# A change to a kernel

A Trainium2 kernel in raw Bass. Each change is traced through the code before it is run; then its result is given, and at the end why.

## The inputs

The reference program's inputs, by name, type and shape:

~~~text
x: float32 [16, 128, 256]
ctx_1024: float32 [16, 128, 256]
L0_attn_Wq: float32 [256, 1024]
L0_attn_Wk: float32 [256, 1024]
L0_attn_Wv: float32 [256, 1024]
L0_attn_Wg: float32 [256, 1024]
L0_attn_Wo: float32 [1024, 256]
L0_xattn_W: float32 [256, 256]
L0_ffn_gate_w: float32 [8, 256]
L0_ffn_down_w: float32 [8, 64, 256]
L0_ffn_down_b: float32 [8, 64]
L0_ffn_up_w: float32 [8, 256, 64]
L0_ffn_up_b: float32 [8, 256]
~~~

## The kernel

This version passes the check below. Parts that the changes do not touch are left out, as marked.

~~~python
from contextlib import ExitStack
import numpy as np
import concourse.bass as bass
from concourse import mybir
P = 128
F32 = mybir.dt.float32
F32R = mybir.dt.float32r
I32 = mybir.dt.int32
U32 = mybir.dt.uint32
ALU = mybir.AluOpType
ACT = mybir.ActivationFunctionType
AX = mybir.AxisListType.X
LN_EPS = 1e-5
NORM_EPS = 1e-12
TOPW_EPS = 1e-8
LEVELS = 7
BLOCK = 32
OUTER = LEVELS - 1
INNER = 5
def shape_constants(sequences):
    ident = np.eye(P, dtype=np.float32)
    s = np.arange(P)[:, None] % BLOCK
# ... lines 23 to 25 left out
    owned = np.stack([np.tile(m, (1, sequences)) for m in owned], axis=1).astype(np.float32)
    experts = np.broadcast_to(np.arange(8, dtype=np.float32), (P, 8)).copy()
    return ident, owned, experts
def decoder_kernel(nc, x, ctx, ctxT, wq, wk, wv, wg, wo, xwT, gateT, downT, down_b, up, up_b,
                   ident_c, owned_c, experts_c, out):
    B, T, D = x.shape
    H = wq.shape[1] // P
    KC = D // P
    GB = 4
    NG = B // GB
    N = GB * T
    E = gateT.shape[1]
    EJ = downT.shape[1] // P
    assert T == P and D == 256 and N == 512 and E == 8
    with ExitStack() as stack:
        def sb(name, shape, dt=F32):
            return stack.enter_context(nc.sbuf_tensor(name, shape, dt))
        def bank(name):
            return stack.enter_context(nc.psum_tensor(name, [P, 512], F32))
        def sem(name):
            return stack.enter_context(nc.semaphore(name))
        HI, LO = 0, 1
# ... lines 48 to 56 left out
        ident = sb("ident", [P, P])
        N_IN = GB * BLOCK
# ... lines 59 to 74 left out
        alpha = sb("alpha", [P, 2, N])
# ... lines 76 to 89 left out
        x_mid = sb("x_mid", [P, GB, D])
        xnT2 = sb("xnT2", [P, KC, N])
# ... lines 92 to 94 left out
        probs = sb("probs", [P, GB, T])
        prob_sum = sb("prob_sum", [P, GB])
        prob_rsum = sb("prob_rsum", [P, GB])
        probsT = sb("probsT", [P, GB, T])
# ... lines 99 to 110 left out
        weight_col = sb("weight_col", [P, EJ, GB])
        weightT = sb("weightT", [E, GB, T])
        hidden = sb("hidden", [P, EJ, N])
# ... lines 114 to 129 left out
        tail_mm = (sem("tail_mm0"), sem("tail_mm1"))
        tail_free = (sem("tail_free0"), sem("tail_free1"))
# ... lines 132 to 137 left out
        ln_stat, ln_var, ln_out = sem("ln_stat"), sem("ln_var"), sem("ln_out")
        ln_rstd, rnorm_set, x_res_set = sem("ln_rstd"), sem("rnorm_set"), sem("x_res_set")
        row_stat, max_set, pooled_set, gate_max_set, logits_set, small, weighted = (
            sem(n) for n in ("row_stat", "max_set", "pooled_set", "gate_max_set", "logits_set", "small", "weighted"))
        (XT0, XT1, WO0, WO1, X2T0, X2T1, SCORES, PT, AV0, AV1, X3T0, X3T1,
         GATE, H0, H1, H2, H3, WT, UP0, UP1, KEY0, KEY1) = range(22)
        def fills(i, f):
            if isinstance(i, int) and i == 0:
                return 0 if f <= XT1 else 1
            return 11 * i - 9 + f // 2 - (1 if isinstance(i, int) and i == NG else 0)
        def norms_done(i, k):
            if isinstance(i, int) and i == 0:
                return 0
            return 3 * i - 2 + k - (1 if isinstance(i, int) and i == NG else 0)
        def positive(engine, s, value):
            if not isinstance(value, int) or value > 0:
                engine.wait_ge(s, value)
        def view(tensor, start, dims):
            whole = tensor[:]
            return bass.AP(whole.tensor, whole.offset + start, [list(whole.ap[0])] + dims)
        N_W, N_C = 16 * 7, 16 * 3
        block = stack.enter_context(nc.Block())
        @block.sync
        def _(sp):
# ... lines 162 to 170 left out
            for dst, src in ((ident, ident_c), (owned, owned_c), (experts, experts_c)):
                sp.dma_start(dst[:], src).then_inc(c_in, 16)
            for dst, src, s in ((stage_g, wg, wg_in), (stage_q, wq, wq_in), (stage_k, wk, wk_in), (stage_v, wv, wv_in)):
                sp.dma_start(dst.rearrange("p (c n) -> p c n", c=KC), src.rearrange("(c p) n -> p c n", p=P)).then_inc(s, 16)
# ... lines 175 to 189 left out
            def body(i, last):
                sp.wait_ge(tail_mm[1], fills(i, XT1))
                load_ctxT(i)
                if not last:
                    sp.wait_ge(x_res_set, i + 1)
                    sp.wait_ge(ln_out, norms_done(i, 0) + 1)
                    load_x(i + 1)
                sp.wait_ge(tail_mm[1], fills(i, AV1) + 1)
                load_ctx(i)
                store(i)
# ... lines 200 to 205 left out
        def _(pool):
# ... lines 207 to 211 left out
            def ln_power(i, k):
                pool.wait_ge(ln_var, norms_done(i, k) + 1)
                positive(pool, ln_out, norms_done(i, k))
                nc.gpsimd.tensor_tensor(rstd[:], var_eps[:], neg_half[:, 0:GB], ALU.pow).then_inc(ln_rstd, 1)
# ... lines 216 to 222 left out
            def reciprocal_norms(n, par):
# ... lines 224 to 227 left out
                nc.gpsimd.tensor_tensor(rnorm[:, par].rearrange("p a b -> p (a b)"),
                                        norm_sq[:].rearrange("p a b -> p (a b)"), neg_half[:],
                                        ALU.pow).then_inc(rnorm_set, 1)
            def q_decayed(n, par):
                pool.wait_ge(q_set, n + 1)
                pool.wait_ge(alpha_set, n + 1)
                if not (isinstance(n, int) and n < 2):
                    pool.wait_ge(level_mm, LEVELS * (n - 1))
                nc.gpsimd.tensor_tensor(qk_dec[:, par, 0], q_raw[:, par], alpha[:, par], ALU.mult).then_inc(level0_set, 1)
            def v_scaled(i, h):
                n, par = i * H + h, h % 2
                pool.wait_ge(v_raw_set, i * H + h // 2 * 2 + 2)
                pool.wait_ge(rnorm_set, n + 1)
                if not (isinstance(n, int) and n < 2):
                    pool.wait_ge(o_mm, n - 1)
                nc.gpsimd.tensor_tensor(v_sb[:, par], v_raw[:, h // 2 % 2, :, par],
                                        rnorm[:, par, 1].unsqueeze(2).broadcast_to([P, GB, P]),
                                        ALU.mult).then_inc(v_set, 1)
            def body(i, tail):
                ln_power(i, 0)
                q_decayed(i * H, 0)
                reciprocal_norms(i * H, 0)
                v_scaled(i, 0)
                keep_x(i)
                for h in range(H):
                    if tail and h == 0:
                        ln_power(i, 1)
                    if tail and h == 3:
                        ln_power(i, 2)
                    if h < H - 1:
                        q_decayed(i * H + h + 1, (h + 1) % 2)
                        reciprocal_norms(i * H + h + 1, (h + 1) % 2)
                        v_scaled(i, h + 1)
            body(0, False)
            with pool.Fori(1, NG) as i:
                body(i, True)
            ln_power(NG, 1)
            ln_power(NG, 2)
        @block.scalar
        def _(act):
            def head_in(n, par):
                act.wait_ge(g_mm, n + 1)
                if not (isinstance(n, int) and n < 2):
                    act.wait_ge(level_mm, LEVELS * (n - 1))
                nc.scalar.activation(alpha[:, par], bank_gv[:], ACT.Sigmoid).then_inc(alpha_set, 1)
                act.wait_ge(q_mm, n + 1)
                nc.scalar.copy(q_raw[:, par], bank_q[:]).then_inc(q_set, 1)
                act.wait_ge(k_mm, n + 1)
                nc.scalar.copy(qk_dec[:, par, 1], bank_k[:]).then_inc(k_set, 1)
            def v_out(i, m):
                pair, half = m // 2, m % 2
                act.wait_ge(v_mm, i * H + m + 1)
                positive(act, v_set, i * H + 2 * pair - 2)
                nc.scalar.copy(v_raw[:, pair % 2, 2 * half:2 * half + 2],
                               bank_gv[:].rearrange("p (b h v) -> p b h v", b=2, h=2)).then_inc(v_raw_set, 1)
            def oT_out(n, h):
                act.wait_ge(oT_mm, n + 1)
                nc.scalar.copy(oT_sb[:, h], bank_o[:]).then_inc(oT_set, 1)
            def expand(n):
                positive(act, o_mm, n)
                act.wait_ge(level_mm, LEVELS * (n + 1))
                near = bank_q[:, 0:GB * BLOCK].rearrange("p (b t) -> p b t", b=GB)
                far = bank_q[:, GB * BLOCK:3 * GB * BLOCK].rearrange("p (b t) -> p b t", b=GB)
# ... lines 291 to 297 left out
                last.then_inc(attnT_set, 1)
            def tail_to(dst, i, f):
                act.wait_ge(tail_mm[f % 2], fills(i, f) + 1)
                nc.scalar.copy(dst, tails[f % 2][:]).then_inc(tail_free[f % 2], 1)
            def gelu(i, f):
                j = f - H0
                act.wait_ge(tail_mm[f % 2], fills(i, f) + 1)
                nc.scalar.activation(hidden[:, j], tails[f % 2][:], ACT.Gelu,
                                     bias=downb_sb[:, j:j + 1]).then_inc(tail_free[f % 2], 1)
            def tail_first(i, s):
                if s == 1:
                    tail_to(xnT2[:, 0], i, X2T0)
                    tail_to(xnT2[:, 1], i, X2T1)
                if s == 2:
                    tail_to(probsT[:].rearrange("p b t -> p (b t)"), i, PT)
                if s == 4:
                    tail_to(xnT2[:, 0], i, X3T0)
                    tail_to(xnT2[:, 1], i, X3T1)
                if s == 6:
                    gelu(i, H3)
            def tail_middle(i, s):
                if s == 1:
                    act.wait_ge(max_set, i)
                    for b in range(GB):
                        last = nc.scalar.activation(probs[:, b], tail0[:, T * b:T * b + T], ACT.Exp,
                                                    bias=neg_max[:, b:b + 1], accum_out=prob_sum[:, b:b + 1])
                    last.then_inc(tail_free[0], 1)
                if s == 5:
                    act.wait_ge(logits_set, i)
                    nc.scalar.activation(gate_exp[:], logits[:], ACT.Exp).then_inc(gate_exp_set, 1)
                    gelu(i, H0)
            def tail_last(i, s):
                if s == 5:
                    gelu(i, H1)
                    gelu(i, H2)
            def split_weights(k):
                act.wait_ge((wg_in, wq_in, wk_in, wv_in)[k], 16)
                parts, whole = staged[k]
                nc.scalar.copy(parts[:, HI].rearrange("p c n -> p (c n)"), whole).then_inc(w_hi, 1)
            def body(i, tail, first=False):
                if first:
                    split_weights(0)
                for c in range(KC):
                    act.wait_ge(tail_mm[c], fills(i, XT0 + c) + 1)
                    nc.scalar.copy(xnT[:, HI, c], tails[c][:]).then_inc(xT_hi, 1)
                if first:
                    for k in range(1, 4):
                        split_weights(k)
                head_in(i * H, 0)
                v_out(i, 0)
                v_out(i, 1)
                if tail:
                    oT_out(i * H - 1, H - 1)
                for h in range(H):
                    n = i * H + h
                    if tail:
                        tail_first(i, h)
                    if h < H - 1:
                        head_in(n + 1, (h + 1) % 2)
                    if tail:
                        tail_middle(i, h)
                    if h + 2 < H:
                        v_out(i, h + 2)
                    expand(n)
                    if h > 0:
                        oT_out(n - 1, h - 1)
                    if tail:
                        tail_last(i, h)
                for c in range(KC):
                    tail_to(projT[:, c].rearrange("p b t -> p (b t)"), i, KEY0 + c)
            act.wait_ge(consts_set, 1)
# ... lines 369 to 371 left out
                body(i, True)
            oT_out(NG * H - 1, H - 1)
            for s in range(H):
                tail_first(NG, s)
                tail_middle(NG, s)
                tail_last(NG, s)
        @block.vector
        def _(dve):
            def wait_first(s, value):
                dve.wait_ge(s, value)
                nc.vector.memset(scratch[:], 0.0)
            def ln_stats(i, k, src):
                for b in range(GB):
                    last = nc.vector.bn_stats(stats[:, b], src[:, b])
                last.then_inc(ln_stat, 1)
            def ln_variance(i, k):
                base = norms_done(i, k)
                wait_first(ln_stat, 2 * base + 1)
                for b in range(GB):
                    last = nc.vector.bn_aggr(mean_var[:, b], stats[:, b])
                last.then_inc(ln_stat, 1)
                dve.wait_ge(ln_stat, 2 * base + 2)
                nc.vector.tensor_scalar(var_eps[:], mean_var[:, :, 1], LN_EPS, None, ALU.add).then_inc(ln_var, 1)
            def ln_normalize(i, k, src):
                dve.wait_ge(ln_rstd, norms_done(i, k) + 1)
                if k > 0:
                    f = (None, XT1, X2T1)[k]
                    if not (isinstance(i, int) and i == NG and k == 1):
                        dve.wait_ge(tail_mm[1], fills(i, f) + 1)
                for b in range(GB):
                    last = nc.vector.tensor_scalar(xn[:, b], src[:, b], mean_var[:, b, 0:1], rstd[:, b:b + 1],
                                                   ALU.subtract, ALU.mult)
                last.then_inc(ln_out, 1)
# ... lines 405 to 419 left out
            def mask(n, half):
                slots = slice(0, 4) if half == 0 else slice(4, 6)
                of_bank = (bank_lo, bank_hi)[half][:, 0:(4 if half == 0 else 2) * N_IN]
                dve.wait_ge(level_mm, LEVELS * n + (3 if half == 0 else 5))
                nc.vector.tensor_tensor(by_level[:, slots].rearrange("p l b t -> p l (b t)"),
                                        of_bank.rearrange("p (l m) -> p l m", m=N_IN),
                                        owned[:, slots], ALU.mult).then_inc(masked, 1)
                if half == 1:
                    dve.wait_ge(masked, 2 * n + 2)
                    positive(dve, attnT_set, n)
                    nc.vector.tensor_reduce(blocks[:].rearrange("p b t -> p (b t)"),
                                            by_level[:].rearrange("p l b t -> p (b t) l"), AX,
                                            ALU.add).then_inc(blocks_set, 1)
            def squares_in(n):
                dve.wait_ge(norm_mm, n + 1)
                positive(dve, rnorm_set, n)
                nc.vector.tensor_tensor(self_diag[:].rearrange("p (a b) t -> p a (b t)", a=2),
                                        bank_k[:, 0:2 * N_IN].rearrange("p (a m) -> p a m", a=2),
                                        owned[:, 0:1].broadcast_to([P, 2, N_IN]), ALU.mult).then_inc(self_set, 1)
                dve.wait_ge(self_set, 2 * n + 1)
                nc.vector.tensor_reduce(self_sq[:], self_diag[:], AX, ALU.add).then_inc(self_set, 1)
                dve.wait_ge(self_set, 2 * n + 2)
                nc.vector.tensor_scalar(norm_sq[:].rearrange("p a b -> p (a b)"), self_sq[:],
                                        NORM_EPS * NORM_EPS, None, ALU.max).then_inc(norm_sq_set, 1)
            def o_scaled(n, par):
                dve.wait_ge(o_mm, n + 1)
                positive(dve, oT_mm, n)
                nc.vector.tensor_tensor(o_sb[:], bank_o[:].rearrange("p (b v) -> p b v", b=GB),
                                        rnorm[:, par, 0].unsqueeze(2).broadcast_to([P, GB, P]),
                                        ALU.mult).then_inc(o_set, 1)
            SMALL = 11
            def softmaxed_gate(i, part):
                count = [SMALL * (i - 1) + (0, 5, 9)[part]]
                def link(ins, plain=False):
                    ins.then_inc(small, 1)
                    count[0] = count[0] + 1
                    (wait_first if plain else dve.wait_ge)(small, count[0])
                def wide(a):
                    return a.unsqueeze(2).broadcast_to([P, GB, E])
# ... lines 459 to 494 left out
            def cross_residual(i, f):
                dve.wait_ge(tail_mm[f % 2], fills(i, f) + 1)
                for m in range(2):
                    b = 2 * (f - AV0) + m
                    ins = nc.vector.scalar_tensor_tensor(
                        out=x_mid[:, b], in0=tails[f % 2][:, D * m:D * m + D], scalar=prob_rsum[:, b:b + 1],
                        in1=x_mid[:, b], op0=ALU.mult, op1=ALU.add)
                ins.then_inc(tail_free[f % 2], 1)
            def last_residual(i, f):
                dve.wait_ge(out_free, 16 * i)
                k = f - UP0
                dve.wait_ge(tail_mm[k], fills(i, f) + 1)
                nc.vector.tensor_tensor(out_sb[:, 2 * k:2 * k + 2],
                                        tails[k][:].rearrange("p (b d) -> p b d", b=2),
                                        x_mid[:, 2 * k:2 * k + 2], ALU.add).then_inc(tail_free[k], 1)
            def weigh(i, j):
                dve.wait_ge(tail_free[(H0 + j) % 2], fills(i, H0 + j) + 1)
                hj = hidden[:, j].rearrange("p (b t) -> p b t", b=GB)
                nc.vector.tensor_tensor(hj, hj, weight_col[:, j].unsqueeze(2).broadcast_to([P, GB, T]),
                                        ALU.mult).then_inc(weighted, 1)
            def tail_part(i, s, slot):
                at = (s, slot)
                if at == (0, 2):
                    for f in (WO0, WO1):
                        dve.wait_ge(tail_free[f % 2], fills(i, f) + 1)
                    ln_stats(i, 1, x_mid)
                if at == (0, 3):
                    ln_variance(i, 1)
                if at == (0, 5):
                    ln_normalize(i, 1, x_mid)
                if at == (1, 5):
                    dve.wait_ge(tail_mm[0], fills(i, SCORES) + 1)
                    nc.vector.tensor_reduce(row_max[:], tail0[:].rearrange("p (b t) -> p b t", b=GB), AX,
                                            ALU.max).then_inc(row_stat, 1)
                    dve.wait_ge(row_stat, 2 * (i - 1) + 1)
                    nc.vector.tensor_scalar(neg_max[:], row_max[:], -1.0, None, ALU.mult).then_inc(max_set, 1)
                if at == (2, 2):
                    dve.wait_ge(tail_free[0], fills(i, SCORES) + 1)
                    nc.vector.reciprocal(prob_rsum[:], prob_sum[:]).then_inc(row_stat, 1)
                if at == (2, 5):
                    dve.wait_ge(row_stat, 2 * (i - 1) + 2)
                    cross_residual(i, AV0)
                if at == (2, 6):
                    cross_residual(i, AV1)
                if at == (3, 1):
                    for f in (AV0, AV1):
                        dve.wait_ge(tail_free[f % 2], fills(i, f) + 1)
                    ln_stats(i, 2, x_mid)
                if at == (3, 2):
                    ln_variance(i, 2)
                if at == (3, 4):
                    ln_normalize(i, 2, x_mid)
                if s == 4 and slot in (2, 3):
                    c = slot - 2
                    dve.wait_ge(tail_free[c], fills(i, X3T0 + c) + 1)
                    nc.vector.tensor_reduce(pooled[:, GB * c:GB * c + GB],
                                            xnT2[:, c].rearrange("p (b t) -> p b t", b=GB), AX,
                                            ALU.add).then_inc(pooled_set, 1)
                if at == (5, 1):
                    dve.wait_ge(tail_mm[0], fills(i, GATE) + 1)
                    nc.vector.tensor_scalar(logits[:].rearrange("p b e -> p (b e)"), tail0[:, 0:GB * E], 1.0 / T, None,
                                            ALU.mult).then_inc(tail_free[0], 1)
                    dve.wait_ge(tail_free[0], fills(i, GATE) + 1)
                    nc.vector.tensor_reduce(gate_max[:], logits[:], AX, ALU.max).then_inc(gate_max_set, 1)
                    dve.wait_ge(gate_max_set, i)
                    nc.vector.tensor_tensor(logits[:], logits[:], gate_max[:].unsqueeze(2).broadcast_to([P, GB, E]),
                                            ALU.subtract).then_inc(logits_set, 1)
                if s == 5 and slot in (4, 5, 6):
                    softmaxed_gate(i, slot - 4)
                if s == 6 and slot in (1, 2, 3, 4):
                    weigh(i, slot - 1)
                if at == (7, 0):
                    dve.wait_ge(tail_mm[1], fills(i, WT) + 1)
                    nc.vector.tensor_copy(weightT[:].rearrange("e b t -> e (b t)"), tail1[0:E, :]).then_inc(tail_free[1], 1)
                if at == (7, 3):
                    last_residual(i, UP0)
                if at == (7, 5):
                    last_residual(i, UP1)
            def split_weights(k):
                dve.wait_ge(w_hi, k + 1)
                parts, whole = staged[k]
                upper = parts[:, HI].bitcast(F32).rearrange("p c n -> p (c n)")
                nc.vector.tensor_tensor(parts[:, LO].rearrange("p c n -> p (c n)"), whole, upper,
                                        ALU.subtract).then_inc(w_split, 1)
            def body(i, tail, first=False):
                dve.wait_ge(x_in, 16 * (i + 1))
                ln_stats(i, 0, x_next)
                ln_variance(i, 0)
                ln_normalize(i, 0, x_next)
                for c in range(KC):
                    dve.wait_ge(xT_hi, KC * i + c + 1)
                    nc.vector.tensor_tensor(xnT[:, LO, c], tails[c][:], xnT[:, HI, c].bitcast(F32),
                                            ALU.subtract).then_inc(tail_free[c], 1)
                if first:
                    for k in range(4):
                        split_weights(k)
                if tail:
                    o_scaled(i * H - 1, (H - 1) % 2)
                squares_in(i * H)
                if tail:
                    residual(i)
                for h in range(H):
                    n, par, more = i * H + h, h % 2, h < H - 1
                    if tail:
                        tail_part(i, h, 0)
                    for l in range(1, LEVELS):
                        decay(n, par, l)
                        if l == 3:
                            mask(n, 0)
                        if l == 4 and h > 0:
                            o_scaled(n - 1, 1 - par)
                        if l == 5 and more:
                            squares_in(n + 1)
                        if l == 6:
                            mask(n, 1)
                        if tail:
                            tail_part(i, h, l)
            dve.wait_ge(c_in, N_C)
            body(0, False, first=True)
# ... lines 614 to 621 left out
        def _(pe):
            mm = nc.tensor.matmul
            PARTS = ((HI, HI), (HI, LO), (LO, HI))
# ... lines 625 to 630 left out
            def project_g(i, h):
                n = i * H + h
                positive(pe, v_raw_set, n + (1 if h > 0 else 0))
                project(wg_sb, bank_gv, h).then_inc(g_mm, 1)
            def project_q(n, h):
                positive(pe, attnT_set, n - (1 if h > 0 else 0))
                project(wq_sb, bank_q, h).then_inc(q_mm, 1)
            def project_k(n, h):
                positive(pe, norm_sq_set, n)
                project(wk_sb, bank_k, h).then_inc(k_mm, 1)
            def project_v(i, m):
                pair, half = m // 2, m % 2
                if m != 1:
                    pe.wait_ge(alpha_set, i * H + max(m, 1))
                else:
                    pe.wait_ge(v_raw_set, i * H + 1)
                for k in range(2):
                    b = 2 * half + k
                    for c in range(KC):
                        for part, (a, w) in enumerate(PARTS):
                            last = mm(bank_gv[:, 2 * P * k:2 * P * k + 2 * P], xnT[:, a, c, T * b:T * b + T],
                                      wv_sb[:, w, c, 2 * P * pair:2 * P * pair + 2 * P],
                                      start=(c == 0 and part == 0), stop=(c == KC - 1 and part == 2))
                last.then_inc(v_mm, 1)
            def norms(n, par):
                pe.wait_ge(q_set, n + 1)
                pe.wait_ge(k_set, n + 1)
                block_products(bank_k, 0, q_raw[:, par], q_raw[:, par])
                block_products(bank_k, 1, qk_dec[:, par, 1], qk_dec[:, par, 1]).then_inc(norm_mm, 1)
# ... lines 660 to 692 left out
            def attend(n, par):
                positive(pe, oT_set, n)
                pe.wait_ge(attnT_set, n + 1)
                pe.wait_ge(v_set, n + 1)
                for b in range(GB):
                    last = mm(bank_o[:, P * b:P * b + P], attnT[:, b], v_sb[:, par, b], start=True, stop=True)
                last.then_inc(o_mm, 1)
            def attend_transposed(n):
                pe.wait_ge(o_set, n + 1)
                for b in range(GB):
                    last = nc.tensor.transpose(bank_o[:, P * b:P * b + P], o_sb[:, b], ident[:])
                last.then_inc(oT_mm, 1)
            def fill(i, f):
                positive(pe, tail_free[f % 2], fills(i, f))
                return tails[f % 2]
            def transposed(i, f0):
                for c in range(KC):
                    dst = fill(i, f0 + c)
                    for b in range(GB):
                        last = nc.tensor.transpose(dst[:, T * b:T * b + T], xn[:, b, P * c:P * c + P], ident[:])
                    last.then_inc(tail_mm[(f0 + c) % 2], 1)
# ... lines 714 to 722 left out
            def output_projection(i):
                pe.wait_ge(oT_set, H * i)
                for f in (WO0, WO1):
                    dst = fill(i, f)
                    for m in range(2):
                        b = 2 * (f - WO0) + m
                        for h in range(H):
                            last = mm(dst[:, D * m:D * m + D], oT_sb[:, h, T * b:T * b + T], wo_sb[:, h],
                                      start=(h == 0), stop=(h == H - 1))
                    last.then_inc(tail_mm[f % 2], 1)
            def up_projection(i, b):
                k, m = b // 2, b % 2
                dst = tails[k]
                if m == 0:
                    pe.wait_ge(weighted, EJ * i)
                    pe.wait_ge(tail_free[1], fills(i, WT) + 1)
                    fill(i, UP0 + k)
                for j in range(EJ):
                    mm(dst[:, D * m:D * m + D], hidden[:, j, T * b:T * b + T], up_sb[:, j],
                       start=(j == 0), stop=False)
                last = mm(dst[:, D * m:D * m + D], weightT[:, b], upb_sb[:], start=False, stop=True)
                if m == 1:
                    last.then_inc(tail_mm[k], 1)
            def tail_middle(i, s):
                if s == 1:
                    pe.wait_ge(tail_free[0], fills(i, X2T0) + 1)
                    pe.wait_ge(tail_free[1], fills(i, X2T1) + 1)
                    dst = fill(i, SCORES)
                    for b in range(GB):
                        for c in range(KC):
                            last = mm(dst[:, T * b:T * b + T], xnT2[:, c, T * b:T * b + T], projT[:, c, b],
                                      start=(c == 0), stop=(c == KC - 1))
                    last.then_inc(tail_mm[0], 1)
                if s == 2:
                    pe.wait_ge(tail_free[1], fills(i, PT) + 1)
                    pe.wait_ge(ctx_in, 16 * i)
                    for f in (AV0, AV1):
                        dst = fill(i, f)
                        for m in range(2):
                            b = 2 * (f - AV0) + m
                            last = mm(dst[:, D * m:D * m + D], probsT[:, b], ctx_sb[:, b], start=True, stop=True)
                        last.then_inc(tail_mm[f % 2], 1)
            def tail_last(i, s):
                if s == 0 or s == 3:
                    pe.wait_ge(ln_out, norms_done(i, 1 if s == 0 else 2) + 1)
                    transposed(i, X2T0 if s == 0 else X3T0)
                if s == 1:
                    pe.wait_ge(tail_free[0], fills(i, SCORES) + 1)
                    dst = fill(i, PT)
                    for b in range(GB):
                        last = nc.tensor.transpose(dst[:, T * b:T * b + T], probs[:, b], ident[:])
                    last.then_inc(tail_mm[1], 1)
                if s == 4:
                    pe.wait_ge(pooled_set, KC * i)
                    dst = fill(i, GATE)
                    for b in range(GB):
                        for c in range(KC):
                            last = mm(dst[:, E * b:E * b + E],
                                      pooled[:, GB * c + b:GB * c + b + 1].broadcast_to([P, P]), gate_sb[:, c],
                                      start=(c == 0), stop=(c == KC - 1))
                    last.then_inc(tail_mm[0], 1)
                if s == 4 or s == 5:
                    for f in (H0,) if s == 4 else (H1, H2, H3):
                        j = f - H0
                        dst = fill(i, f)
                        for c in range(KC):
                            last = mm(dst[:], down_sb[:, c, P * j:P * j + P], xnT2[:, c], start=(c == 0),
                                      stop=(c == KC - 1))
                        last.then_inc(tail_mm[f % 2], 1)
                if s == 6:
                    pe.wait_ge(small, 11 * i)
                    dst = fill(i, WT)
                    for b in range(GB):
                        last = nc.tensor.transpose(dst[0:E, T * b:T * b + T], weight[:, b], ident[:])
                    last.then_inc(tail_mm[1], 1)
            def body(i, tail, first=False):
                n = i * H
                pe.wait_ge(ln_out, norms_done(i, 0) + 1)
                transposed(i, XT0)
                if tail:
                    attend(n - 1, (H - 1) % 2)
                pe.wait_ge(tail_free[1], fills(i, XT1) + 1)
                pe.wait_ge(tail_free[0], fills(i, XT0) + 1)
                if first:
                    pe.wait_ge(w_split, 1)
# ... lines 808 to 823 left out
                for h in range(H):
                    n, par, more = i * H + h, h % 2, h < H - 1
                    up = tail and not more
                    level(n, par, 0, more)
                    if more:
                        project_g(i, h + 1)
                    if up:
                        up_projection(i, 0)
                    level(n, par, 1, more)
                    if more:
                        project_q(n + 1, h + 1)
                    if up:
                        up_projection(i, 1)
                    level(n, par, 2, more)
                    if more:
                        project_k(n + 1, h + 1)
                    if up:
                        up_projection(i, 2)
                    level(n, par, 3, more)
                    if h > 0:
                        attend(n - 1, 1 - par)
                    if tail:
                        tail_middle(i, h)
                    level(n, par, 4, more)
                    if more:
                        norms(n + 1, 1 - par)
                    if up:
                        up_projection(i, 3)
                    level(n, par, 5, more)
                    if h + 2 < H:
                        project_v(i, h + 2)
                    level(n, par, 6, more)
                    if h > 0:
                        attend_transposed(n - 1)
                    if tail:
                        tail_last(i, h)
                if first:
                    pe.wait_ge(w_in, N_W)
                cross_keys(i)
# ... lines 863 to 868 left out
            attend_transposed(NG * H - 1)
            output_projection(NG)
            for s in range(H):
                tail_middle(NG, s)
                tail_last(NG, s)
            for b in range(GB):
                up_projection(NG, b)
def kernel(x, ctx_1024, L0_attn_Wq, L0_attn_Wk, L0_attn_Wv, L0_attn_Wg, L0_attn_Wo, L0_xattn_W,
# ... lines 877 to 879 left out
    E, BN, D = L0_ffn_down_w.shape
    ident, owned, experts = shape_constants(4)
# ... lines 882 to 896 left out
    args = [nc.dram_tensor(name, a.shape, mybir.dt.from_np(a.dtype), kind="ExternalInput").ap()
            for name, a in arrays.items()]
    out = nc.dram_tensor("out_dram", x.shape, F32, kind="ExternalOutput").ap()
# ... lines 900 to 903 left out
~~~

## The check

Each version is built for the chip and then run in the instruction-level simulator with its race detector on. The run must end, and the outputs must be finite and agree with the reference within bounds. A version can fail by a data race, a semaphore race, a deadlock, NaN or inf, wrong values, a read of memory that it has not written, or a refusal by the build. The simulator fills memory that was never written with NaN and refuses most reads of bytes that still belong to an earlier tile.

## Change 1, to the kernel above

~~~diff
--- before.py
+++ after.py
@@ -155,6 +155,7 @@
         def view(tensor, start, dims):
             whole = tensor[:]
             return bass.AP(whole.tensor, whole.offset + start, [list(whole.ap[0])] + dims)
+        SMALL = 11
         N_W, N_C = 16 * 7, 16 * 3
         block = stack.enter_context(nc.Block())
         @block.sync
@@ -243,6 +244,12 @@
                 nc.gpsimd.tensor_tensor(v_sb[:, par], v_raw[:, h // 2 % 2, :, par],
                                         rnorm[:, par, 1].unsqueeze(2).broadcast_to([P, GB, P]),
                                         ALU.mult).then_inc(v_set, 1)
+            def weigh(i, j):
+                pool.wait_ge(tail_free[(H0 + j) % 2], fills(i, H0 + j) + 1)
+                pool.wait_ge(small, SMALL * i)
+                hj = hidden[:, j].rearrange("p (b t) -> p b t", b=GB)
+                nc.gpsimd.tensor_tensor(hj, hj, weight_col[:, j].unsqueeze(2).broadcast_to([P, GB, T]),
+                                        ALU.mult).then_inc(weighted, 1)
             def body(i, tail):
                 ln_power(i, 0)
                 q_decayed(i * H, 0)
@@ -250,30 +257,40 @@
                 v_scaled(i, 0)
                 keep_x(i)
                 for h in range(H):
+                    if h < H - 1:
+                        q_decayed(i * H + h + 1, (h + 1) % 2)
                     if tail and h == 0:
                         ln_power(i, 1)
                     if tail and h == 3:
                         ln_power(i, 2)
                     if h < H - 1:
-                        q_decayed(i * H + h + 1, (h + 1) % 2)
                         reciprocal_norms(i * H + h + 1, (h + 1) % 2)
                         v_scaled(i, h + 1)
+                    if tail and h == 6:
+                        for j in range(EJ):
+                            weigh(i, j)
             body(0, False)
             with pool.Fori(1, NG) as i:
                 body(i, True)
             ln_power(NG, 1)
             ln_power(NG, 2)
+            for j in range(EJ):
+                weigh(NG, j)
         @block.scalar
         def _(act):
-            def head_in(n, par):
+            def head_in(n, par, hook):
+                hook("first")
                 act.wait_ge(g_mm, n + 1)
                 if not (isinstance(n, int) and n < 2):
                     act.wait_ge(level_mm, LEVELS * (n - 1))
                 nc.scalar.activation(alpha[:, par], bank_gv[:], ACT.Sigmoid).then_inc(alpha_set, 1)
+                hook("alpha")
                 act.wait_ge(q_mm, n + 1)
                 nc.scalar.copy(q_raw[:, par], bank_q[:]).then_inc(q_set, 1)
+                hook("q")
                 act.wait_ge(k_mm, n + 1)
                 nc.scalar.copy(qk_dec[:, par, 1], bank_k[:]).then_inc(k_set, 1)
+                hook("k")
             def v_out(i, m):
                 pair, half = m // 2, m % 2
                 act.wait_ge(v_mm, i * H + m + 1)
@@ -304,32 +321,31 @@
                 act.wait_ge(tail_mm[f % 2], fills(i, f) + 1)
                 nc.scalar.activation(hidden[:, j], tails[f % 2][:], ACT.Gelu,
                                      bias=downb_sb[:, j:j + 1]).then_inc(tail_free[f % 2], 1)
-            def tail_first(i, s):
-                if s == 1:
+            def tail_part(i, s, place):
+                at = (s, place)
+                if at == (1, "alpha"):
                     tail_to(xnT2[:, 0], i, X2T0)
                     tail_to(xnT2[:, 1], i, X2T1)
-                if s == 2:
-                    tail_to(probsT[:].rearrange("p b t -> p (b t)"), i, PT)
-                if s == 4:
-                    tail_to(xnT2[:, 0], i, X3T0)
-                    tail_to(xnT2[:, 1], i, X3T1)
-                if s == 6:
-                    gelu(i, H3)
-            def tail_middle(i, s):
-                if s == 1:
+                if at == (2, "first"):
                     act.wait_ge(max_set, i)
                     for b in range(GB):
                         last = nc.scalar.activation(probs[:, b], tail0[:, T * b:T * b + T], ACT.Exp,
                                                     bias=neg_max[:, b:b + 1], accum_out=prob_sum[:, b:b + 1])
                     last.then_inc(tail_free[0], 1)
-                if s == 5:
+                if at == (2, "q"):
+                    tail_to(probsT[:].rearrange("p b t -> p (b t)"), i, PT)
+                if at == (4, "alpha"):
+                    tail_to(xnT2[:, 0], i, X3T0)
+                    tail_to(xnT2[:, 1], i, X3T1)
+                if at == (5, "k"):
                     act.wait_ge(logits_set, i)
                     nc.scalar.activation(gate_exp[:], logits[:], ACT.Exp).then_inc(gate_exp_set, 1)
                     gelu(i, H0)
-            def tail_last(i, s):
-                if s == 5:
+                if at == (5, "last"):
                     gelu(i, H1)
                     gelu(i, H2)
+                if at == (6, "first"):
+                    gelu(i, H3)
             def split_weights(k):
                 act.wait_ge((wg_in, wq_in, wk_in, wv_in)[k], 16)
                 parts, whole = staged[k]
@@ -343,26 +359,24 @@
                 if first:
                     for k in range(1, 4):
                         split_weights(k)
-                head_in(i * H, 0)
+                head_in(i * H, 0, lambda place: None)
                 v_out(i, 0)
                 v_out(i, 1)
                 if tail:
                     oT_out(i * H - 1, H - 1)
                 for h in range(H):
                     n = i * H + h
-                    if tail:
-                        tail_first(i, h)
+                    def hook(place):
+                        if tail:
+                            tail_part(i, h, place)
                     if h < H - 1:
-                        head_in(n + 1, (h + 1) % 2)
-                    if tail:
-                        tail_middle(i, h)
+                        head_in(n + 1, (h + 1) % 2, hook)
                     if h + 2 < H:
                         v_out(i, h + 2)
                     expand(n)
                     if h > 0:
                         oT_out(n - 1, h - 1)
-                    if tail:
-                        tail_last(i, h)
+                    hook("last")
                 for c in range(KC):
                     tail_to(projT[:, c].rearrange("p b t -> p (b t)"), i, KEY0 + c)
             act.wait_ge(consts_set, 1)
@@ -372,18 +386,18 @@
                 body(i, True)
             oT_out(NG * H - 1, H - 1)
             for s in range(H):
-                tail_first(NG, s)
-                tail_middle(NG, s)
-                tail_last(NG, s)
+                for place in ("first", "alpha", "q", "k", "last"):
+                    tail_part(NG, s, place)
         @block.vector
         def _(dve):
             def wait_first(s, value):
                 dve.wait_ge(s, value)
                 nc.vector.memset(scratch[:], 0.0)
-            def ln_stats(i, k, src):
-                for b in range(GB):
+            def ln_stats(i, k, src, half=None):
+                for b in range(GB) if half is None else (2 * half, 2 * half + 1):
                     last = nc.vector.bn_stats(stats[:, b], src[:, b])
-                last.then_inc(ln_stat, 1)
+                if half != 0:
+                    last.then_inc(ln_stat, 1)
             def ln_variance(i, k):
                 base = norms_done(i, k)
                 wait_first(ln_stat, 2 * base + 1)
@@ -447,7 +461,6 @@
                 nc.vector.tensor_tensor(o_sb[:], bank_o[:].rearrange("p (b v) -> p b v", b=GB),
                                         rnorm[:, par, 0].unsqueeze(2).broadcast_to([P, GB, P]),
                                         ALU.mult).then_inc(o_set, 1)
-            SMALL = 11
             def softmaxed_gate(i, part):
                 count = [SMALL * (i - 1) + (0, 5, 9)[part]]
                 def link(ins, plain=False):
@@ -507,50 +520,47 @@
                 nc.vector.tensor_tensor(out_sb[:, 2 * k:2 * k + 2],
                                         tails[k][:].rearrange("p (b d) -> p b d", b=2),
                                         x_mid[:, 2 * k:2 * k + 2], ALU.add).then_inc(tail_free[k], 1)
-            def weigh(i, j):
-                dve.wait_ge(tail_free[(H0 + j) % 2], fills(i, H0 + j) + 1)
-                hj = hidden[:, j].rearrange("p (b t) -> p b t", b=GB)
-                nc.vector.tensor_tensor(hj, hj, weight_col[:, j].unsqueeze(2).broadcast_to([P, GB, T]),
-                                        ALU.mult).then_inc(weighted, 1)
             def tail_part(i, s, slot):
                 at = (s, slot)
-                if at == (0, 2):
+                if at == (0, 1):
                     for f in (WO0, WO1):
                         dve.wait_ge(tail_free[f % 2], fills(i, f) + 1)
-                    ln_stats(i, 1, x_mid)
+                if s == 0 and slot in (1, 2):
+                    ln_stats(i, 1, x_mid, slot - 1)
                 if at == (0, 3):
                     ln_variance(i, 1)
-                if at == (0, 5):
+                if at == (0, 6):
                     ln_normalize(i, 1, x_mid)
-                if at == (1, 5):
+                if at == (1, 6):
                     dve.wait_ge(tail_mm[0], fills(i, SCORES) + 1)
                     nc.vector.tensor_reduce(row_max[:], tail0[:].rearrange("p (b t) -> p b t", b=GB), AX,
                                             ALU.max).then_inc(row_stat, 1)
                     dve.wait_ge(row_stat, 2 * (i - 1) + 1)
                     nc.vector.tensor_scalar(neg_max[:], row_max[:], -1.0, None, ALU.mult).then_inc(max_set, 1)
-                if at == (2, 2):
+                if at == (2, 3):
                     dve.wait_ge(tail_free[0], fills(i, SCORES) + 1)
                     nc.vector.reciprocal(prob_rsum[:], prob_sum[:]).then_inc(row_stat, 1)
-                if at == (2, 5):
+                if at == (2, 6):
                     dve.wait_ge(row_stat, 2 * (i - 1) + 2)
                     cross_residual(i, AV0)
-                if at == (2, 6):
+                if at == (3, 0):
                     cross_residual(i, AV1)
                 if at == (3, 1):
                     for f in (AV0, AV1):
                         dve.wait_ge(tail_free[f % 2], fills(i, f) + 1)
-                    ln_stats(i, 2, x_mid)
-                if at == (3, 2):
+                if s == 3 and slot in (1, 2):
+                    ln_stats(i, 2, x_mid, slot - 1)
+                if at == (3, 3):
                     ln_variance(i, 2)
-                if at == (3, 4):
+                if at == (3, 6):
                     ln_normalize(i, 2, x_mid)
-                if s == 4 and slot in (2, 3):
-                    c = slot - 2
+                if s == 4 and slot in (3, 6):
+                    c = slot // 6
                     dve.wait_ge(tail_free[c], fills(i, X3T0 + c) + 1)
                     nc.vector.tensor_reduce(pooled[:, GB * c:GB * c + GB],
                                             xnT2[:, c].rearrange("p (b t) -> p b t", b=GB), AX,
                                             ALU.add).then_inc(pooled_set, 1)
-                if at == (5, 1):
+                if at == (5, 2):
                     dve.wait_ge(tail_mm[0], fills(i, GATE) + 1)
                     nc.vector.tensor_scalar(logits[:].rearrange("p b e -> p (b e)"), tail0[:, 0:GB * E], 1.0 / T, None,
                                             ALU.mult).then_inc(tail_free[0], 1)
@@ -559,16 +569,16 @@
                     dve.wait_ge(gate_max_set, i)
                     nc.vector.tensor_tensor(logits[:], logits[:], gate_max[:].unsqueeze(2).broadcast_to([P, GB, E]),
                                             ALU.subtract).then_inc(logits_set, 1)
-                if s == 5 and slot in (4, 5, 6):
-                    softmaxed_gate(i, slot - 4)
-                if s == 6 and slot in (1, 2, 3, 4):
-                    weigh(i, slot - 1)
+                if at == (5, 6):
+                    softmaxed_gate(i, 0)
+                if s == 6 and slot in (1, 2):
+                    softmaxed_gate(i, slot)
                 if at == (7, 0):
                     dve.wait_ge(tail_mm[1], fills(i, WT) + 1)
                     nc.vector.tensor_copy(weightT[:].rearrange("e b t -> e (b t)"), tail1[0:E, :]).then_inc(tail_free[1], 1)
                 if at == (7, 3):
                     last_residual(i, UP0)
-                if at == (7, 5):
+                if at == (7, 6):
                     last_residual(i, UP1)
             def split_weights(k):
                 dve.wait_ge(w_hi, k + 1)
@@ -601,12 +611,12 @@
                         decay(n, par, l)
                         if l == 3:
                             mask(n, 0)
-                        if l == 4 and h > 0:
+                        if l == 5 and h > 0:
                             o_scaled(n - 1, 1 - par)
-                        if l == 5 and more:
-                            squares_in(n + 1)
                         if l == 6:
                             mask(n, 1)
+                        if l == 6 and more:
+                            squares_in(n + 1)
                         if tail:
                             tail_part(i, h, l)
             dve.wait_ge(c_in, N_C)
@@ -743,8 +753,12 @@
                 last = mm(dst[:, D * m:D * m + D], weightT[:, b], upb_sb[:], start=False, stop=True)
                 if m == 1:
                     last.then_inc(tail_mm[k], 1)
-            def tail_middle(i, s):
-                if s == 1:
+            def tail_part(i, s, l):
+                at = (s, l)
+                if at == (1, 1) or at == (4, 1):
+                    pe.wait_ge(ln_out, norms_done(i, 1 if s == 1 else 2) + 1)
+                    transposed(i, X2T0 if s == 1 else X3T0)
+                if at == (1, 3):
                     pe.wait_ge(tail_free[0], fills(i, X2T0) + 1)
                     pe.wait_ge(tail_free[1], fills(i, X2T1) + 1)
                     dst = fill(i, SCORES)
@@ -753,7 +767,13 @@
                             last = mm(dst[:, T * b:T * b + T], xnT2[:, c, T * b:T * b + T], projT[:, c, b],
                                       start=(c == 0), stop=(c == KC - 1))
                     last.then_inc(tail_mm[0], 1)
-                if s == 2:
+                if at == (2, 2):
+                    pe.wait_ge(tail_free[0], fills(i, SCORES) + 1)
+                    dst = fill(i, PT)
+                    for b in range(GB):
+                        last = nc.tensor.transpose(dst[:, T * b:T * b + T], probs[:, b], ident[:])
+                    last.then_inc(tail_mm[1], 1)
+                if at == (2, 4):
                     pe.wait_ge(tail_free[1], fills(i, PT) + 1)
                     pe.wait_ge(ctx_in, 16 * i)
                     for f in (AV0, AV1):
@@ -762,17 +782,7 @@
                             b = 2 * (f - AV0) + m
                             last = mm(dst[:, D * m:D * m + D], probsT[:, b], ctx_sb[:, b], start=True, stop=True)
                         last.then_inc(tail_mm[f % 2], 1)
-            def tail_last(i, s):
-                if s == 0 or s == 3:
-                    pe.wait_ge(ln_out, norms_done(i, 1 if s == 0 else 2) + 1)
-                    transposed(i, X2T0 if s == 0 else X3T0)
-                if s == 1:
-                    pe.wait_ge(tail_free[0], fills(i, SCORES) + 1)
-                    dst = fill(i, PT)
-                    for b in range(GB):
-                        last = nc.tensor.transpose(dst[:, T * b:T * b + T], probs[:, b], ident[:])
-                    last.then_inc(tail_mm[1], 1)
-                if s == 4:
+                if at == (5, 1):
                     pe.wait_ge(pooled_set, KC * i)
                     dst = fill(i, GATE)
                     for b in range(GB):
@@ -781,16 +791,16 @@
                                       pooled[:, GB * c + b:GB * c + b + 1].broadcast_to([P, P]), gate_sb[:, c],
                                       start=(c == 0), stop=(c == KC - 1))
                     last.then_inc(tail_mm[0], 1)
-                if s == 4 or s == 5:
-                    for f in (H0,) if s == 4 else (H1, H2, H3):
+                if at == (5, 1) or at == (5, 6):
+                    for f in (H0,) if l == 1 else (H1, H2, H3):
                         j = f - H0
                         dst = fill(i, f)
                         for c in range(KC):
                             last = mm(dst[:], down_sb[:, c, P * j:P * j + P], xnT2[:, c], start=(c == 0),
                                       stop=(c == KC - 1))
                         last.then_inc(tail_mm[f % 2], 1)
-                if s == 6:
-                    pe.wait_ge(small, 11 * i)
+                if at == (6, 6):
+                    pe.wait_ge(small, SMALL * i)
                     dst = fill(i, WT)
                     for b in range(GB):
                         last = nc.tensor.transpose(dst[0:E, T * b:T * b + T], weight[:, b], ident[:])
@@ -824,39 +834,26 @@
                 for h in range(H):
                     n, par, more = i * H + h, h % 2, h < H - 1
                     up = tail and not more
-                    level(n, par, 0, more)
-                    if more:
-                        project_g(i, h + 1)
-                    if up:
-                        up_projection(i, 0)
-                    level(n, par, 1, more)
-                    if more:
-                        project_q(n + 1, h + 1)
-                    if up:
-                        up_projection(i, 1)
-                    level(n, par, 2, more)
-                    if more:
-                        project_k(n + 1, h + 1)
-                    if up:
-                        up_projection(i, 2)
-                    level(n, par, 3, more)
-                    if h > 0:
-                        attend(n - 1, 1 - par)
-                    if tail:
-                        tail_middle(i, h)
-                    level(n, par, 4, more)
-                    if more:
-                        norms(n + 1, 1 - par)
-                    if up:
-                        up_projection(i, 3)
-                    level(n, par, 5, more)
-                    if h + 2 < H:
-                        project_v(i, h + 2)
-                    level(n, par, 6, more)
-                    if h > 0:
-                        attend_transposed(n - 1)
-                    if tail:
-                        tail_last(i, h)
+                    for l in range(LEVELS):
+                        level(n, par, l, more)
+                        if l == 6 and h > 0:
+                            attend_transposed(n - 1)
+                        if tail:
+                            tail_part(i, h, l)
+                        if l == 0 and more:
+                            project_g(i, h + 1)
+                        if l == 1 and more:
+                            project_q(n + 1, h + 1)
+                        if l == 2 and more:
+                            project_k(n + 1, h + 1)
+                        if l == 3 and h > 0:
+                            attend(n - 1, 1 - par)
+                        if l == 4 and more:
+                            norms(n + 1, 1 - par)
+                        if l == 5 and h + 2 < H:
+                            project_v(i, h + 2)
+                        if up and l in (0, 1, 2, 4):
+                            up_projection(i, min(l, 3))
                 if first:
                     pe.wait_ge(w_in, N_W)
                 cross_keys(i)
@@ -869,8 +866,8 @@
             attend_transposed(NG * H - 1)
             output_projection(NG)
             for s in range(H):
-                tail_middle(NG, s)
-                tail_last(NG, s)
+                for l in range(LEVELS):
+                    tail_part(NG, s, l)
             for b in range(GB):
                 up_projection(NG, b)
 def kernel(x, ctx_1024, L0_attn_Wq, L0_attn_Wk, L0_attn_Wv, L0_attn_Wg, L0_attn_Wo, L0_xattn_W,
~~~

### Trace

1. Inventory, in diff order.
   - `SMALL = 11` moves to the outer scope.
   - Pool gains `weigh` (hidden, weight_col, tail_free, small, weighted), called at h == 6 and after the loop. `q_decayed` moves ahead of `ln_power`.
   - ACT: `head_in` takes hooks. The tail work sits at first/alpha/q/k/last.
   - DVE: `ln_stats` splits into halves, `weigh` leaves, and slots shift. `o_scaled` goes to l == 5, and `squares_in` to l == 6 after `mask`.
   - PE: transposes, scores, PT, AV, GATE, H and WT get (s, l) places. The loop over levels is rewritten, and the epilogue runs all places.

2. Fill numbering. For i = 1, `fills` is 2 + f//2. Bank 0 runs XT0 2, WO0 3, X2T0 4, SCORES 5, AV0 6, X3T0 7, GATE 8, H1 9, H3 10, UP0 11, KEY0 12. Bank 1 runs XT1 2, WO1 3, X2T1 4, PT 5, AV1 6, X3T1 7, H0 8, H2 9, WT 10, UP1 11, KEY1 12. The new PE order is (1,1) X2T, (1,3) SCORES, (2,2) PT, (2,4) AV, (4,1) X3T, (5,1) GATE and H0, (5,6) H1 H2 H3, (6,6) WT, then UP. That is the same sequence on each bank, so each threshold keeps its meaning.

3. Is X2T a cycle? PE (1,1) waits `ln_out`, set by DVE (0,6). That needs `ln_rstd` from Pool at h = 0, now behind `q_decayed` of head 1, which needs q_set and alpha_set from ACT at h = 0 (PE levels 0 and 1). DVE at l = 6 also passes `mask` (level_mm 7n+5, PE through level 4) and `squares_in` (norm_mm, PE l == 4). All precede PE (1,1). ACT (1,"alpha") waits X2T before q_mm, and PE issues the transposes before `project_q`. No cycle.

4. Scores and exp. PE (1,3) waits both X2T frees, already due from ACT. DVE (1,6) waits SCORES and raises max_set. ACT (2,"first") waits max_set before head 3's alpha. PE needs that exp at (2,2); up to there it needs from ACT nothing later than the previous head. ACT (2,"q") copies PT before waiting k_mm, while PE emits PT before `project_k`. PE (2,4) then sees PT freed. DVE (2,3) reads prob_sum after SCORES is freed. It closes.

5. Cross residual and third norm. DVE (2,6) takes AV0; `tail_part(i, 3, 0)` takes AV1. The frees are waited at (3,1), before either half of `ln_stats` reads x_mid. Half 0 raises nothing and half 1 raises ln_stat once, so `2 * base + 1` still means all four. The Trainium skill's PSUM page describes the VectorE queue as strict FIFO, but its VectorE page warns that program order does not protect a read-after-write. `ln_variance` does wait on a later instruction's increment before `bn_aggr`. Pool `ln_power(i, 2)` at h = 3 waits DVE (3,3), which needs head 3's operands, made by Pool at h = 2. DVE (3,6) then feeds PE (4,1).

6. Pooled and gate. `slot // 6` gives 0 for slot 3 and 1 for slot 6. PE (5,1) waits pooled_set 2i. H0 reads both halves of xnT2: the GATE fill covers X3T0 and the H0 fill covers X3T1. DVE (5,2) frees GATE and raises logits_set; ACT (5,"k") makes gate_exp and gelu H0.

7. Does PE (5,6) block itself? H3 on bank 0 waits for H1 to be freed, done by ACT at (5,"last"). Before it ACT runs `v_out(i, 7)`, which needs PE `project_v` at l == 5; `expand(n)`, which needs level_mm 7(n+1) and masked blocks; and `oT_out(n - 1)`, which needs `attend_transposed(n - 1)`. The new loop has `if l == 6 and h > 0: attend_transposed(n - 1)` ahead of `tail_part`, so the increment is already issued. It in turn needs `o_scaled` at DVE l = 5, which waits o_mm from PE l = 3. H2 needs gelu H0, in the k hook. This is the tightest place, and it holds.

8. `weigh` on Pool. Operands are hidden and weight_col, both SBUF, so the rule that GpSimd cannot reach PSUM is not touched. ACT writes hidden[:, j], and Pool waits tail_free on bank 1, 0, 1, 0 at 8+1, 9+1, 9+1, 10+1 for i = 1, matching H0..H3. weight_col's writer is in `softmaxed_gate`, partly left out. The wait `small >= 11 * i` is the full count of parts 0, 5, 9 with two links after 9; the lines writing it are not printed.

9. Does Pool get there? At h = 6 it needs head 7's q_set (ACT h = 6), norm_sq from DVE (6, l 6), and small 11i from DVE (6,2). ACT frees H3 at (6,"first"), after PE (5,6). PE first needs `weighted` 4i at h = 7, l = 0. Nothing among Pool's inputs comes from there. In the epilogue the calls follow `ln_power(NG, 2)`, so nothing before them needs weighted.

10. Lost DVE ordering. Can the next iteration overwrite hidden or weight_col early? PE waits weighted 4i before UP0. DVE waits UP0 at (7,3) and UP1 at (7,6), then later raises logits_set, which ACT waits before gelu H0. DVE's own rewrite of weight_col comes after those waits. Both write-after-read cases are covered through PE.

11. rnorm and `o_scaled`. Pool's `reciprocal_norms(n+1)` writes the parity that `o_scaled(n-1)` reads. Moving `o_scaled` to l = 5 and `squares_in` to l = 6 keeps the reader ahead of the norm_sq increment on DVE. `project_k(n+1)` at PE l == 2 needs norm_sq_set n+1, given by `squares_in(n)`: for h > 0 in the previous head, before that head's slot-6 tail wait, and for h = 0 before the loop over heads. Closed.

12. Up projection. `l in (0, 1, 2, 4)` with `min(l, 3)` gives b = 0, 1, 2, 3. b = 0 waits WT freed, by DVE (7,0), which needs WT from PE (6,6). DVE (7,3) and (7,6) follow PE l = 1 and l = 4. KEY fills then find both banks free. ACT hooks for h = 7 are absent except "last", and no ACT work sits at s = 7.

13. Epilogue. PE runs s, l in order, ACT its five places, DVE through lines left out. (0,6), (1,1), (1,"alpha") and (1,3) chain as before; H3 waits on gelu H1 with ACT free to run it. The DVE loop must cover slots 0 to 6; those lines are not printed, though slots 0 and 6 were already used in the passing version.

14. Weighing. No printed line gives a cycle or an unordered access. The riskiest new access is Pool's read of weight_col, held by `pool.wait_ge(small, SMALL * i)`; next is the H3 fill, held by the early `attend_transposed`. The forecast is a pass, with remaining doubt in the unprinted `softmaxed_gate` and `level` lines.

Verdict before the run: it passes the check (chance of passing: 85 in 100).

### Result

The version passed the check.

## Why change 1 passed

A near version deadlocked:

~~~text
DeadlockException: Deadlock detected!
simulate(): machine quiescent with 22 timeline(s) still parked — deadlock:
  Core 0: PE waits for ACT, ACT waits for PE.
  The program has branches, so an instruction said to be still to come may never run.
  Core 0: PE is stuck at I-5545 (Matmult, kernel.py:799): tail_free0 (Sem124) is 9 and must be >= 10. ACT I-703 (TensorCopy, kernel.py:318) adds 1 on each pass of its loop, and ACT is stuck in that loop at I-853; 19 more instructions would add to it.
  Core 0: ACT is stuck at I-853 (TensorCopy, kernel.py:302): oT_mm (Sem121) is 12 and must be >= 13. PE I-4075 (Matmult, kernel.py:713) adds 1 on each pass of its loop, and PE is stuck
~~~

From that version to this one:

~~~diff
--- before.py
+++ after.py
@@ -837,4 +837,6 @@
                     for l in range(LEVELS):
                         level(n, par, l, more)
+                        if l == 6 and h > 0:
+                            attend_transposed(n - 1)
                         if tail:
                             tail_part(i, h, l)
@@ -851,6 +853,4 @@
                         if l == 5 and h + 2 < H:
                             project_v(i, h + 2)
-                        if l == 6 and h > 0:
-                            attend_transposed(n - 1)
                         if up and l in (0, 1, 2, 4):
                             up_projection(i, min(l, 3))
~~~

The place most easily broken is head 5 of each looped iteration. There `tail_part(i, 5, 6)` on PE issues H1, H2 and H3. H1 and H3 share bank 0, so `fill(i, H3)` waits until ACT has run `gelu(i, H1)`. ACT reaches that only at `hook("last")`, after `oT_out(n - 1, h - 1)`, which waits for `oT_mm`. The line `if l == 6 and h > 0:` with `attend_transposed(n - 1)` stands before `tail_part`, so PE issues that increment before it can park.

In the near version these two lines came after `tail_part`. Its message fits i = 1 exactly. `fills(1, H3)` is 2 + 16 // 2 = 10, and tail_free0 is 9 where 10 is needed. With n = 13, `oT_out(12, 4)` needs oT_mm 13, and it is 12. PE waits for the gelu of H1, ACT waits for the transposes of head 12, and these stood behind PE's own wait.

The rule comes from the code and the message: an engine that parks on a wait cannot issue an increment placed behind it. The early transposes complete no such loop: `o_set` comes from `o_scaled` at DVE l == 5, fed by `attend` at PE l == 3.

The trace in hindsight. The forecast was right. Step 7 decided it: it named the H3 fill, the wait on `oT_out(n - 1)` and the early `attend_transposed(n - 1)`, which is the cycle in the near version's message. Steps 8, 13 and 14 said openly that lines of `softmaxed_gate`, `level` or the DVE epilogue were missing; step 7 also leaned on the partly printed `expand`. In the simulator the pass settles the doubt about the writer of weight_col before Pool reads it and about the slots of the DVE epilogue; it settles neither for the chip.

To carry over. When work moves between places in per-engine loops, take each wait on a bank to be freed, list every wait that the freeing engine meets first, and check that the parked engine has already issued the increments that they need from it, directly or through other engines.
